# Batched pair products: one PE-summed block per tile in a transposed layout, a new MLP schedule, and paced first-tile loads

A Trainium2 kernel in raw Bass, reviewed for correctness before it was run.

## The reference

~~~python
import numpy as np
import jax
import jax.numpy as jnp
def _softmax(x, axis=-1):
    return jax.nn.softmax(x, axis=axis)
def _gelu(x):
    return jax.nn.gelu(x, approximate=True)
def _silu(x):
    return jax.nn.silu(x)
def _sigmoid(x):
    return jax.nn.sigmoid(x)
def _layernorm(x, axis=-1, eps=1e-05):
    m = jnp.mean(x, axis=axis, keepdims=True)
    v = jnp.var(x, axis=axis, keepdims=True)
    return (x - m) / jnp.sqrt(v + eps)
def _scatter_add(tgt, idx, src, axis=0):
    return tgt.at[idx].add(src)
def _segment_sum(src, seg, n):
    return jax.ops.segment_sum(src, seg, n)
kernel_name = 'mk_dlrm_tower_d1_rec_r8_17b2c2'
def setup_inputs(seed: int=0):
    np.random.seed(seed)
    _w = jnp.asarray
    def _rec_inputs():
        import jax
        import jax.numpy as jnp
        _tk = jax.random.key(seed)
        dense_ctx = jax.random.normal(jax.random.fold_in(_tk, 190), (2048, 16), jnp.float32)
        ids = jnp.stack([jax.random.randint(jax.random.fold_in(_tk, 200 + f), (2048,), 0, v, jnp.int32) for f, v in enumerate([1000, 125000, 12500, 1250, 12500, 125000, 1000, 12500, 125000, 1000, 1000, 1250, 12500, 12500, 1250, 1000, 1250, 12500, 1250, 12500, 1000, 1000, 1000, 12500, 1250, 1250, 1250, 1000, 1250, 1000, 1000, 1000])], axis=1)
        tbl_0 = 0.05 * jax.random.normal(jax.random.fold_in(_tk, 500 + 0), (1000, 64), jnp.float32)
        tbl_1 = 0.05 * jax.random.normal(jax.random.fold_in(_tk, 500 + 1), (125000, 64), jnp.float32)
        tbl_2 = 0.05 * jax.random.normal(jax.random.fold_in(_tk, 500 + 2), (12500, 64), jnp.float32)
        tbl_3 = 0.05 * jax.random.normal(jax.random.fold_in(_tk, 500 + 3), (1250, 64), jnp.float32)
        tbl_4 = 0.05 * jax.random.normal(jax.random.fold_in(_tk, 500 + 4), (12500, 64), jnp.float32)
        tbl_5 = 0.05 * jax.random.normal(jax.random.fold_in(_tk, 500 + 5), (125000, 64), jnp.float32)
        tbl_6 = 0.05 * jax.random.normal(jax.random.fold_in(_tk, 500 + 6), (1000, 64), jnp.float32)
        tbl_7 = 0.05 * jax.random.normal(jax.random.fold_in(_tk, 500 + 7), (12500, 64), jnp.float32)
        tbl_8 = 0.05 * jax.random.normal(jax.random.fold_in(_tk, 500 + 8), (125000, 64), jnp.float32)
        tbl_9 = 0.05 * jax.random.normal(jax.random.fold_in(_tk, 500 + 9), (1000, 64), jnp.float32)
        tbl_10 = 0.05 * jax.random.normal(jax.random.fold_in(_tk, 500 + 10), (1000, 64), jnp.float32)
        tbl_11 = 0.05 * jax.random.normal(jax.random.fold_in(_tk, 500 + 11), (1250, 64), jnp.float32)
        tbl_12 = 0.05 * jax.random.normal(jax.random.fold_in(_tk, 500 + 12), (12500, 64), jnp.float32)
        tbl_13 = 0.05 * jax.random.normal(jax.random.fold_in(_tk, 500 + 13), (12500, 64), jnp.float32)
        tbl_14 = 0.05 * jax.random.normal(jax.random.fold_in(_tk, 500 + 14), (1250, 64), jnp.float32)
        tbl_15 = 0.05 * jax.random.normal(jax.random.fold_in(_tk, 500 + 15), (1000, 64), jnp.float32)
        tbl_16 = 0.05 * jax.random.normal(jax.random.fold_in(_tk, 500 + 16), (1250, 64), jnp.float32)
        tbl_17 = 0.05 * jax.random.normal(jax.random.fold_in(_tk, 500 + 17), (12500, 64), jnp.float32)
        tbl_18 = 0.05 * jax.random.normal(jax.random.fold_in(_tk, 500 + 18), (1250, 64), jnp.float32)
        tbl_19 = 0.05 * jax.random.normal(jax.random.fold_in(_tk, 500 + 19), (12500, 64), jnp.float32)
        tbl_20 = 0.05 * jax.random.normal(jax.random.fold_in(_tk, 500 + 20), (1000, 64), jnp.float32)
        tbl_21 = 0.05 * jax.random.normal(jax.random.fold_in(_tk, 500 + 21), (1000, 64), jnp.float32)
        tbl_22 = 0.05 * jax.random.normal(jax.random.fold_in(_tk, 500 + 22), (1000, 64), jnp.float32)
        tbl_23 = 0.05 * jax.random.normal(jax.random.fold_in(_tk, 500 + 23), (12500, 64), jnp.float32)
        tbl_24 = 0.05 * jax.random.normal(jax.random.fold_in(_tk, 500 + 24), (1250, 64), jnp.float32)
        tbl_25 = 0.05 * jax.random.normal(jax.random.fold_in(_tk, 500 + 25), (1250, 64), jnp.float32)
        tbl_26 = 0.05 * jax.random.normal(jax.random.fold_in(_tk, 500 + 26), (1250, 64), jnp.float32)
        tbl_27 = 0.05 * jax.random.normal(jax.random.fold_in(_tk, 500 + 27), (1000, 64), jnp.float32)
        tbl_28 = 0.05 * jax.random.normal(jax.random.fold_in(_tk, 500 + 28), (1250, 64), jnp.float32)
        tbl_29 = 0.05 * jax.random.normal(jax.random.fold_in(_tk, 500 + 29), (1000, 64), jnp.float32)
        tbl_30 = 0.05 * jax.random.normal(jax.random.fold_in(_tk, 500 + 30), (1000, 64), jnp.float32)
        tbl_31 = 0.05 * jax.random.normal(jax.random.fold_in(_tk, 500 + 31), (1000, 64), jnp.float32)
        _rk = jax.random.fold_in(_tk, 7)
        W_top1 = 0.0441942 * jax.random.normal(jax.random.fold_in(_tk, 801), (512, 512), jnp.float32)
        W_top2 = 0.0441942 * jax.random.normal(jax.random.fold_in(_tk, 802), (512, 256), jnp.float32)
        W_top3 = 0.0625 * jax.random.normal(jax.random.fold_in(_tk, 803), (256, 1), jnp.float32)
        b_top1 = jnp.zeros((512,), jnp.float32)
        b_top2 = jnp.zeros((256,), jnp.float32)
        return (dense_ctx, ids, tbl_0, tbl_1, tbl_2, tbl_3, tbl_4, tbl_5, tbl_6, tbl_7, tbl_8, tbl_9, tbl_10, tbl_11, tbl_12, tbl_13, tbl_14, tbl_15, tbl_16, tbl_17, tbl_18, tbl_19, tbl_20, tbl_21, tbl_22, tbl_23, tbl_24, tbl_25, tbl_26, tbl_27, tbl_28, tbl_29, tbl_30, tbl_31, W_top1, b_top1, W_top2, b_top2, W_top3)
    dense_ctx, ids, tbl_0, tbl_1, tbl_2, tbl_3, tbl_4, tbl_5, tbl_6, tbl_7, tbl_8, tbl_9, tbl_10, tbl_11, tbl_12, tbl_13, tbl_14, tbl_15, tbl_16, tbl_17, tbl_18, tbl_19, tbl_20, tbl_21, tbl_22, tbl_23, tbl_24, tbl_25, tbl_26, tbl_27, tbl_28, tbl_29, tbl_30, tbl_31, W_top1, b_top1, W_top2, b_top2, W_top3 = _rec_inputs()
    def _L0_rec_setup():
        import jax, jax.numpy as jnp
        import numpy as np
        B = 256
        NUM_FIELDS = 32
        EMBED = 64
        P = NUM_FIELDS * (NUM_FIELDS - 1) // 2
        _ROW, _COL = np.triu_indices(NUM_FIELDS, k=1)
        ROW_IDX = jnp.asarray(_ROW, dtype=jnp.int32)
        COL_IDX = jnp.asarray(_COL, dtype=jnp.int32)
        key = jax.random.key(seed)
        k1, k2 = jax.random.split(key)
        emb_inputs = jax.random.normal(k1, (B, NUM_FIELDS, EMBED), dtype=jnp.float32)
        fan_in = P * EMBED
        fan_out = EMBED
        std = float(np.sqrt(2.0 / (fan_in + fan_out)))
        kernel = jax.random.normal(k2, (EMBED, P, EMBED), dtype=jnp.float32) * std
        return {'emb_inputs': emb_inputs, 'kernel': kernel}
    _L0_rec_all = _L0_rec_setup()
    _L0_rec_in = {k: v for k, v in _L0_rec_all.items() if k in ('kernel',)}
    del _L0_rec_all
    return {'dense_ctx': dense_ctx, 'ids': ids, 'tbl_0': tbl_0, 'tbl_1': tbl_1, 'tbl_2': tbl_2, 'tbl_3': tbl_3, 'tbl_4': tbl_4, 'tbl_5': tbl_5, 'tbl_6': tbl_6, 'tbl_7': tbl_7, 'tbl_8': tbl_8, 'tbl_9': tbl_9, 'tbl_10': tbl_10, 'tbl_11': tbl_11, 'tbl_12': tbl_12, 'tbl_13': tbl_13, 'tbl_14': tbl_14, 'tbl_15': tbl_15, 'tbl_16': tbl_16, 'tbl_17': tbl_17, 'tbl_18': tbl_18, 'tbl_19': tbl_19, 'tbl_20': tbl_20, 'tbl_21': tbl_21, 'tbl_22': tbl_22, 'tbl_23': tbl_23, 'tbl_24': tbl_24, 'tbl_25': tbl_25, 'tbl_26': tbl_26, 'tbl_27': tbl_27, 'tbl_28': tbl_28, 'tbl_29': tbl_29, 'tbl_30': tbl_30, 'tbl_31': tbl_31, 'W_top1': W_top1, 'b_top1': b_top1, 'W_top2': W_top2, 'b_top2': b_top2, 'W_top3': W_top3, 'L0_rec_kernel': _L0_rec_in['kernel']}
def reference(dense_ctx, ids, tbl_0, tbl_1, tbl_2, tbl_3, tbl_4, tbl_5, tbl_6, tbl_7, tbl_8, tbl_9, tbl_10, tbl_11, tbl_12, tbl_13, tbl_14, tbl_15, tbl_16, tbl_17, tbl_18, tbl_19, tbl_20, tbl_21, tbl_22, tbl_23, tbl_24, tbl_25, tbl_26, tbl_27, tbl_28, tbl_29, tbl_30, tbl_31, W_top1, b_top1, W_top2, b_top2, W_top3, L0_rec_kernel):
    import jax
    import jax.numpy as jnp
    def _L0_rec_ref(emb_inputs, kernel):
        import jax, jax.numpy as jnp
        import numpy as np
        B = 256
        NUM_FIELDS = 32
        EMBED = 64
        P = NUM_FIELDS * (NUM_FIELDS - 1) // 2
        _ROW, _COL = np.triu_indices(NUM_FIELDS, k=1)
        ROW_IDX = jnp.asarray(_ROW, dtype=jnp.int32)
        COL_IDX = jnp.asarray(_COL, dtype=jnp.int32)
        p = emb_inputs[:, ROW_IDX]
        q = emb_inputs[:, COL_IDX]
        return jnp.einsum('bne,hne,bnh->bn', p, kernel, q)
    e = jnp.stack([tbl_0[ids[:, 0]], tbl_1[ids[:, 1]], tbl_2[ids[:, 2]], tbl_3[ids[:, 3]], tbl_4[ids[:, 4]], tbl_5[ids[:, 5]], tbl_6[ids[:, 6]], tbl_7[ids[:, 7]], tbl_8[ids[:, 8]], tbl_9[ids[:, 9]], tbl_10[ids[:, 10]], tbl_11[ids[:, 11]], tbl_12[ids[:, 12]], tbl_13[ids[:, 13]], tbl_14[ids[:, 14]], tbl_15[ids[:, 15]], tbl_16[ids[:, 16]], tbl_17[ids[:, 17]], tbl_18[ids[:, 18]], tbl_19[ids[:, 19]], tbl_20[ids[:, 20]], tbl_21[ids[:, 21]], tbl_22[ids[:, 22]], tbl_23[ids[:, 23]], tbl_24[ids[:, 24]], tbl_25[ids[:, 25]], tbl_26[ids[:, 26]], tbl_27[ids[:, 27]], tbl_28[ids[:, 28]], tbl_29[ids[:, 29]], tbl_30[ids[:, 30]], tbl_31[ids[:, 31]]], axis=1)
    z = _L0_rec_ref(e, L0_rec_kernel)
    z = z.reshape(z.shape[0], -1)
    h = jnp.concatenate([z, dense_ctx], axis=1)
    h = jnp.maximum(h @ W_top1 + b_top1, 0.0)
    h = jnp.maximum(h @ W_top2 + b_top2, 0.0)
    y = h @ W_top3
    return y
_drawn_inputs = setup_inputs
def setup_inputs(seed=0):
    import zlib
    import numpy as np
    out = dict(_drawn_inputs(seed))
    spreads = {'b_top1': (0.0, 0.1), 'b_top2': (0.0, 0.1)}
    factors = {'tbl_0': 8.0,
     'tbl_1': 8.0,
     'tbl_2': 8.0,
     'tbl_3': 8.0,
     'tbl_4': 8.0,
     'tbl_5': 8.0,
     'tbl_6': 8.0,
     'tbl_7': 8.0,
     'tbl_8': 8.0,
     'tbl_9': 8.0,
     'tbl_10': 8.0,
     'tbl_11': 8.0,
     'tbl_12': 8.0,
     'tbl_13': 8.0,
     'tbl_14': 8.0,
     'tbl_15': 8.0,
     'tbl_16': 8.0,
     'tbl_17': 8.0,
     'tbl_18': 8.0,
     'tbl_19': 8.0,
     'tbl_20': 8.0,
     'tbl_21': 8.0,
     'tbl_22': 8.0,
     'tbl_23': 8.0,
     'tbl_24': 8.0,
     'tbl_25': 8.0,
     'tbl_26': 8.0,
     'tbl_27': 8.0,
     'tbl_28': 8.0,
     'tbl_29': 8.0,
     'tbl_30': 8.0,
     'tbl_31': 8.0,
     'L0_rec_kernel': 8.0}
    for name, (base, spread) in spreads.items():
        noise = np.random.default_rng([zlib.crc32(name.encode()), seed]).standard_normal(out[name].shape)
        drawn = base * np.exp(spread * noise) if base else spread * noise
        out[name] = jnp.asarray(drawn.astype(out[name].dtype))
    for name, factor in factors.items():
        out[name] = (out[name] * factor).astype(out[name].dtype)
    return out
~~~

## The kernel before

This version passed the check below.

~~~python
from contextlib import ExitStack
import concourse.bass as bass
from concourse import mybir
ALU = mybir.AluOpType
ACT = mybir.ActivationFunctionType
AX_X = mybir.AxisListType.X
F32 = mybir.dt.float32
I32 = mybir.dt.int32
U32 = mybir.dt.uint32
P = 128
BANK = 512
GF = 8
GS = GF // 2
T_RING = 3
SHARED_RING = 4
PAIRS = 128
CHUNKS = {3: range(0, 16), 6: range(16, 32), 9: range(32, 48), 12: range(48, 64)}
EVAC_AFTER = 2
TR_STEP = (-4, 2, 10, 20)
Z_STEP = 6
MLP_STEP = {("l1", 0): (1, 14), ("l1", 1): (1, 16), ("l1", 2): (1, 19), ("l1", 3): (1, 21),
            ("l2", 0): (1, 24), ("l2", 1): (1, 31), ("l3", 0): (2, 4)}
LAST_STEP = {("l1", 0): 14, ("l1", 1): 16, ("l1", 2): 18, ("l1", 3): 21, ("l2", 0): 23, ("l2", 1): 26, ("l3", 0): 29}
def plan(fields):
    slots = []
    for h in range(fields // GF):
        for g in range(h):
            for a in range(GS * g, GS * g + GS):
                right = range(GF * h, GF * h + GF)
                slots.append((("cross", g, h, a), [[(2 * a + x, j) for j in right] for x in (0, 1)]))
        f = [GF * h + x for x in range(GF)]
        slots.append((("first", h, h, None),
                      [[(f[x], j) for j in f[2:8]] + [(f[4 + x], j) for j in f[6:8]] for x in (0, 1)]))
        slots.append((("second", h, h, None),
                      [[(f[2], j) for j in f[4:8]] + [(f[0], f[1]), (f[4], f[5])],
                       [(f[3], j) for j in f[4:8]] + [(f[3], f[2]), (f[7], f[6])]]))
    return slots
def runs(pairs):
    out = []
    for m, (i, _) in enumerate(pairs):
        if out and out[-1][0] == i:
            out[-1][2] += 1
        else:
            out.append([i, m, 1])
    return out
def z_columns(size, dense):
    half, at, columns = len(size) // 2, 0, {}
    for s in range(1, len(size), 2):
        columns[s] = at
        at += size[s]
    at += dense
    for s in [*range(half, 2 * half, 2), *range(0, half, 2)]:
        columns[s] = at
        at += size[s]
    return columns
def dlrm_tower(nc, dense, ids, tables, W1, b1, W2, b2, W3, KT, out):
    B, DC = dense.shape
    NF = len(tables)
    D = tables[0].shape[1]
    H1, H2 = W2.shape
    TILES = B // P
    NP = NF * (NF - 1) // 2
    GROUPS = NF // GF
    KC = W1.shape[0] // P
    M1, M2 = H1 // P, H2 // P
    SLOTS = plan(NF)
    NS = len(SLOTS)
    SIZE = [len(halves[0]) + len(halves[1]) for _, halves in SLOTS]
    K_AT = [sum(SIZE[:s]) for s in range(NS)]
    Z_AT = z_columns(SIZE, DC)
    DENSE_AT = 2 * P - DC
    assert Z_AT[NS // 2] == 2 * P and Z_AT[0] == 3 * P and all(SIZE[s] == 2 * GF for s in range(0, NS, 2))
    assert sum(SIZE) == NP and NP + DC == KC * P and 2 * D == P and TILES % 2 == 0
    STEPS = TILES * NS
    first_left = [min(s for s, (k, _) in enumerate(SLOTS) if k[1] == g) for g in range(GROUPS)]
    first_right = [min(s for s, (k, _) in enumerate(SLOTS) if k[2] == g) for g in range(GROUPS)]
    last_right = [max(s for s, (k, _) in enumerate(SLOTS) if k[2] == g) for g in range(GROUPS)]
    MLPS = [(2 * x, 2 * x + 1) for x in range(TILES // 2 - 1)] + [(TILES - 2,), (TILES - 1,)]
    def batch(t, s):
        b = s // (NS // 2)
        return b if s % 2 == 0 and (b == 0 or t < TILES - 1) else None
    SHARED = [(t, s) for t in range(TILES) for s in range(NS) if batch(t, s) is None]
    shared_at = {x: n for n, x in enumerate(SHARED)}
    BATCHES = [(t, b) for t in range(TILES) for b in (0, 1) if b == 0 or t < TILES - 1]
    batch_at = {x: n for n, x in enumerate(BATCHES)}
    batch_end = [NS * t + NS // 2 * b + NS // 2 - 2 for t, b in BATCHES]
    chunk_at = {end + lag: (n, hs) for n, end in enumerate(batch_end) for lag, hs in CHUNKS.items()}
    evac_at = {end + max(CHUNKS) + EVAC_AFTER: n for n, end in enumerate(batch_end)}
    def shared_until(t):
        return sum(tt <= t for tt, _ in SHARED)
    uses = []
    for t in range(TILES):
        for g in range(GROUPS):
            uses.append((max(-1, NS * t + TR_STEP[g]), "tr", t, g))
        if t < TILES - 1:
            uses.append((NS * (t + 1) + Z_STEP, "z", t, 0))
    for x, tiles in enumerate(MLPS[:-1]):
        steps = LAST_STEP if len(tiles) == 1 else MLP_STEP
        for (what, m), at in steps.items():
            at = NS * (tiles[-1] + at[0]) + at[1] if len(tiles) == 2 else NS * (TILES - 1) + at
            uses.append((at, what, x, m))
    uses.sort(key=lambda x: x[0])
    ordinal = {use[1:]: n for n, use in enumerate(uses)}
    uses_at = {}
    for n, (at, *use) in enumerate(uses):
        uses_at.setdefault(at, []).append((n, *use))
    ctx = ExitStack()
    with ctx:
        def sb(name, shape, dt):
            return ctx.enter_context(nc.sbuf_tensor(name, shape, dt))
        def sem(name):
            return ctx.enter_context(nc.semaphore(name))
        kst = sb("kst", [P, NP * D // 2], F32)
        E = sb("E", [P, 2, NF, D], F32)
        eT = sb("eT", [P, NF // 2, P], F32)
        prod = sb("prod", [P, SHARED_RING, 2 * BANK], F32)
        prod_b = sb("prod_b", [P, 2, PAIRS, D], F32)
        z = sb("z", [P, 2, KC * P], F32)
        zT = sb("zT", [P, KC, 2 * P], F32)
        h1T = sb("h1T", [P, M1, 2 * P], F32)
        h2T = sb("h2T", [P, M2, 2 * P], F32)
        w1 = sb("w1", [P, KC, H1], F32)
        w2 = sb("w2", [P, M1, H2], F32)
        w3 = sb("w3", [P, M2], F32)
        b1c = sb("b1c", [P, M1], F32)
        b2c = sb("b2c", [P, M2], F32)
        ident = sb("ident", [P, P], F32)
        idx = sb("idx", [P, TILES, NF], I32)
        y = sb("y", [1, B], F32)
        T = ctx.enter_context(nc.psum_tensor("T", [P, T_RING, 2 * BANK], F32))
        psE = ctx.enter_context(nc.psum_tensor("psE", [P, BANK], F32))
        psZ = ctx.enter_context(nc.psum_tensor("psZ", [P, BANK], F32))
        idx_first = sem("idx_first")
        idx_rest = sem("idx_rest")
        gathered = [[sem(f"gathered{u}_{g}") for g in range(GROUPS)] for u in range(2)]
        dense_in = [sem(f"dense_in{u}") for u in range(2)]
        weights_in = sem("weights_in")
        k_in = [sem(f"k_in{s}") for s in range(NS)]
        ident_0 = sem("ident_0")
        ident_1 = sem("ident_1")
        bank_full = sem("bank_full")
        bank_free = sem("bank_free")
        t_ready = sem("t_ready")
        mult_done = sem("mult_done")
        dve_reduced = sem("dve_reduced")
        act_reduced = sem("act_reduced")
        summed = sem("summed")
        z_block_out = sem("z_block_out")
        tail_pe = sem("tail_pe")
        tail_act = sem("tail_act")
        y_out = sem("y_out")
        def share(t, s):
            lone = batch(t, s ^ 1) is None
            return {16: 8, 12: 6}[SIZE[s]] if lone else {16: 5, 12: 4}[SIZE[s]]
        def k_cols(s):
            return slice(K_AT[s] * D // 2, (K_AT[s] + SIZE[s]) * D // 2)
        def place(t, s):
            return prod[:, shared_at[t, s] % SHARED_RING, :]
        def place_b(t, s):
            n = batch_at[t, batch(t, s)]
            at = s % (NS // 2) // 2 * 2 * GF
            return prod_b[:, n % 2, at:at + 2 * GF, :].rearrange("p n h -> p (n h)")
        def s_ring(t, s):
            return (NS * t + s) % T_RING
        def z_blocks(t):
            return KC - sum(b[0] == t for b in BATCHES)
        block = ctx.enter_context(nc.Block())
        @block.sync
        def _(sp):
            def load_k(s):
                sp.dma_start(kst[:, k_cols(s)], KT[:, k_cols(s)]).then_inc(k_in[s], 16)
            def load_dense(t):
                sp.dma_start(z[:, t % 2, DENSE_AT:DENSE_AT + DC], dense[bass.ts(t, P), :]).then_inc(dense_in[t % 2], 16)
            def store_y(x):
                start, size = MLPS[x][0] * P, len(MLPS[x]) * P
                sp.dma_start(out[:, start:start + size], y[:, start:start + size]).then_inc(y_out, 16)
            sp.dma_start(idx[:, 0, :], ids[0:P, :]).then_inc(idx_first, 16)
            for s in range(4):
                load_k(s)
            sp.dma_start(idx[:, 1:TILES, :], ids[P:B, :].rearrange("(t p) f -> p t f", p=P)).then_inc(idx_rest, 16)
            for s in range(4, NS):
                load_k(s)
            load_dense(0)
            load_dense(1)
            sp.dma_start(w1[:, :, :], W1.rearrange("(k p) m -> p k m", p=P)).then_inc(weights_in, 16)
            sp.dma_start(w2[:, :, :], W2.rearrange("(k p) m -> p k m", p=P)).then_inc(weights_in, 16)
            sp.dma_start(w3[:, :], W3).then_inc(weights_in, 16)
            sp.dma_start(b1c[:, :], b1).then_inc(weights_in, 16)
            sp.dma_start(b2c[:, :], b2).then_inc(weights_in, 16)
            for t in range(TILES):
                if t >= 1 and t + 1 < TILES:
                    sp.wait_ge(bank_full, ordinal["z", t - 1, 0] + 1)
                    load_dense(t + 1)
                for x, tiles in enumerate(MLPS[:-1]):
                    if ordinal["l3", x, 0] < ordinal.get(("z", t, 0), len(uses)) and (
                            t == 0 or ordinal["l3", x, 0] >= ordinal["z", t - 1, 0]):
                        sp.wait_ge(bank_free, ordinal["l3", x, 0] + 1)
                        store_y(x)
            sp.wait_ge(tail_act, 2 + M1 + M2)
            store_y(len(MLPS) - 1)
            sp.wait_ge(y_out, 16 * len(MLPS))
        @block.gpsimd
        def _(pool):
            def gather(t, f):
                u, g = t % 2, f // GF
                if t == 0 and f == 0:
                    pool.wait_ge(idx_first, 16)
                if t == 1 and f == 0:
                    pool.wait_ge(idx_rest, 16)
                if t >= 1 and NS * (t - 1) + f > 0:
                    pool.wait_ge(mult_done, NS * (t - 1) + f)
                nc.gpsimd.indirect_dma_start(
                    out=E[:, u, f, :], out_offset=None, in_=tables[f],
                    in_offset=bass.IndirectOffsetOnAxis(ap=idx[:, t, f:f + 1].bitcast(U32), axis=0),
                ).then_inc(gathered[u][g], 16)
            nc.gpsimd.memset(ident[:, :], 0.0).then_inc(ident_0, 1)
            for f in range(GF):
                gather(0, f)
            pool.wait_ge(ident_0, 1)
            nc.gpsimd.affine_select(out=ident[:, :], in_=ident[:, :], compare_op=ALU.not_equal, fill=1.0,
                                    base=0, pattern=[[-1, P]], channel_multiplier=1).then_inc(ident_1, 1)
            for f in range(GF, NF):
                gather(0, f)
            for t in range(1, TILES):
                for f in range(NF):
                    gather(t, f)
        @block.scalar
        def _(act):
            def evacuate(n, what, x, m):
                act.wait_ge(bank_full, n + 1)
                if what == "tr":
                    last = nc.scalar.activation(eT[:, GS * m:GS * m + GS, :], psE[:, :].rearrange("p (a b) -> p a b", b=P), ACT.Copy)
                elif what == "z":
                    at = x % 2 * P if x < TILES - 2 else 0
                    k = z_blocks(x)
                    last = nc.scalar.activation(zT[:, 0:k, at:at + P], psE[:, 0:k * P].rearrange("p (k b) -> p k b", b=P), ACT.Copy)
                else:
                    size = len(MLPS[x]) * P
                    if what == "l1":
                        last = nc.scalar.activation(h1T[:, m, 0:size], psE[:, 0:size], ACT.Relu, bias=b1c[:, m:m + 1])
                    elif what == "l2":
                        last = nc.scalar.activation(h2T[:, m, 0:size], psE[:, 0:size], ACT.Relu, bias=b2c[:, m:m + 1])
                    else:
                        last = nc.scalar.activation(y[:, MLPS[x][0] * P:MLPS[x][0] * P + size], psE[0:1, 0:size], ACT.Copy)
                last.then_inc(bank_free, 1)
            def evacuate_block(n):
                t, b = BATCHES[n]
                at = t % 2 * P if t < TILES - 2 else 0
                act.wait_ge(summed, n + 1)
                nc.scalar.activation(zT[:, KC - 1 - b, at:at + P], psZ[:, 0:P], ACT.Copy).then_inc(z_block_out, 1)
            def reduce(t, s):
                act.wait_ge(mult_done, NS * t + s + 1)
                if (t, s - 1) not in shared_at and s == 1 and t >= 2:
                    act.wait_ge(bank_full, ordinal["z", t - 2, 0] + 1)
                for m in range(share(t, s), SIZE[s]):
                    x = place(t, s)[:, m * D:(m + 1) * D]
                    last = nc.scalar.activation(x, x, ACT.Copy, accum_out=z[:, t % 2, Z_AT[s] + m:Z_AT[s] + m + 1])
                last.then_inc(act_reduced, 1)
            for n, *use in uses_at.get(-1, []):
                evacuate(n, *use)
            first_layer = True
            for t in range(TILES):
                for s in range(NS):
                    for n, what, x, m in uses_at.get(NS * t + s + 1, []):
                        if what == "l1" and first_layer:
                            act.wait_ge(weights_in, 5 * 16)
                            first_layer = False
                        evacuate(n, what, x, m)
                    if NS * t + s == 0:
                        for n, *use in uses_at.get(0, []):
                            evacuate(n, *use)
                    if NS * t + s in evac_at:
                        evacuate_block(evac_at[NS * t + s])
                    if (t, s) in shared_at:
                        reduce(t, s)
            act.wait_ge(tail_pe, 1)
            k = z_blocks(TILES - 1)
            nc.scalar.activation(zT[:, 0:k, 0:P], psE[:, 0:k * P].rearrange("p (k b) -> p k b", b=P), ACT.Copy).then_inc(tail_act, 1)
            for m in range(M1):
                act.wait_ge(tail_pe, 2 + m)
                nc.scalar.activation(h1T[:, m, 0:P], T[:, m // 2, m % 2 * BANK:m % 2 * BANK + P], ACT.Relu,
                                     bias=b1c[:, m:m + 1]).then_inc(tail_act, 1)
            for m in range(M2):
                act.wait_ge(tail_pe, 2 + M1 + m)
                nc.scalar.activation(h2T[:, m, 0:P], T[:, 2, m * BANK:m * BANK + P], ACT.Relu,
                                     bias=b2c[:, m:m + 1]).then_inc(tail_act, 1)
            act.wait_ge(tail_pe, 2 + M1 + M2)
            nc.scalar.activation(y[:, B - P:B], psE[0:1, 0:P], ACT.Copy).then_inc(tail_act, 1)
        @block.vector
        def _(dve):
            def multiply(t, s):
                (kind, g, h, _), _ = SLOTS[s]
                u, w = t % 2, SIZE[s] // 2 * D
                if s == first_right[h]:
                    dve.wait_ge(gathered[u][h], 16 * GF * (t // 2 + 1))
                dve.wait_ge(t_ready, NS * t + s + 1)
                if (t, s) in shared_at:
                    before = shared_at[t, s] - SHARED_RING + 1
                    if before > 0:
                        dve.wait_ge(act_reduced, before)
                        dve.wait_ge(dve_reduced, before)
                    p = place(t, s)[:, 0:2 * w].rearrange("p (x c) -> p x c", x=2)
                else:
                    n = batch_at[t, batch(t, s)]
                    if n >= 2 and s % (NS // 2) == 0:
                        dve.wait_ge(summed, n - 1)
                    p = place_b(t, s).rearrange("p (x c) -> p x c", x=2)
                ts = T[:, s_ring(t, s), :].rearrange("p (x c) -> p x c", x=2)
                right = E[:, u, GF * h:GF * h + GF, :]
                def twice(a, c):
                    return right[:, a:c, :].rearrange("p f h -> p (f h)").unsqueeze(1).broadcast_to([P, 2, (c - a) * D])
                if kind == "cross":
                    last = nc.vector.tensor_tensor(p, ts, twice(0, GF), ALU.mult)
                elif kind == "first":
                    nc.vector.tensor_tensor(p[:, :, 0:6 * D], ts[:, :, 0:6 * D], twice(2, 8), ALU.mult)
                    last = nc.vector.tensor_tensor(p[:, :, 6 * D:w], ts[:, :, 6 * D:w], twice(6, 8), ALU.mult)
                else:
                    nc.vector.tensor_tensor(p[:, :, 0:4 * D], ts[:, :, 0:4 * D], twice(4, 8), ALU.mult)
                    last = nc.vector.tensor_tensor(
                        p[:, :, 4 * D:w].rearrange("p x (k h) -> p x k h", h=D), ts[:, :, 4 * D:w].rearrange("p x (k h) -> p x k h", h=D),
                        right.rearrange("p (k f) h -> p f k h", k=2)[:, 1:3, :, :], ALU.mult)
                last.then_inc(mult_done, 1)
            def reduce(t, s):
                k = share(t, s)
                dve.wait_ge(mult_done, NS * t + s + 1)
                nc.vector.tensor_reduce(z[:, t % 2, Z_AT[s]:Z_AT[s] + k], place(t, s)[:, 0:k * D].rearrange("p (n h) -> p n h", h=D),
                                        AX_X, ALU.add).then_inc(dve_reduced, 1)
            for at in range(STEPS + 1):
                t, s = at // NS, at % NS
                if at < STEPS:
                    multiply(t, s)
                    if s == 0 and t >= 2:
                        dve.wait_ge(bank_full, ordinal["z", t - 2, 0] + 1)
                if at >= 1 and ((at - 1) // NS, (at - 1) % NS) in shared_at:
                    reduce((at - 1) // NS, (at - 1) % NS)
        @block.tensor
        def _(pe):
            def transpose_group(t, g):
                pe.wait_ge(gathered[t % 2][g], 16 * GF * (t // 2 + 1))
                for a in range(GS):
                    f = GF * g + 2 * a
                    last = nc.tensor.transpose(psE[:, a * P:(a + 1) * P], E[:, t % 2, f:f + 2, :].rearrange("p f h -> p (f h)"), ident[:, :])
                last.then_inc(bank_full, 1)
            def transpose_z(t):
                pe.wait_ge(dve_reduced, shared_until(t))
                pe.wait_ge(act_reduced, shared_until(t))
                pe.wait_ge(dense_in[t % 2], 16 * (t // 2 + 1))
                for k in range(z_blocks(t)):
                    last = nc.tensor.transpose(psE[:, k * P:(k + 1) * P], z[:, t % 2, k * P:(k + 1) * P], ident[:, :])
                return last
            def layer(o, w, src, blocks):
                for k in range(blocks):
                    last = nc.tensor.matmul(o, w(k), src[:, k, :], start=(k == 0), stop=(k == blocks - 1))
                return last
            def dense_layer(what, m, size, o):
                if what == "l1":
                    return layer(o, lambda k: w1[:, k, m * P:(m + 1) * P], zT[:, :, 0:size], KC)
                if what == "l2":
                    return layer(o, lambda k: w2[:, k, m * P:(m + 1) * P], h1T[:, :, 0:size], M1)
                return layer(o[0:1], lambda k: w3[:, k:k + 1], h2T[:, :, 0:size], M2)
            def use_bank(n, what, x, m):
                if n > 0:
                    pe.wait_ge(bank_free, n)
                if what == "tr":
                    transpose_group(x, m)
                elif what == "z":
                    transpose_z(x).then_inc(bank_full, 1)
                else:
                    if what == "l1" and x == 0 and m == 0:
                        pe.wait_ge(weights_in, 5 * 16)
                    if what == "l1" and m == 0:
                        pe.wait_ge(z_block_out, 1 + max(batch_at[b] for b in BATCHES if b[0] in MLPS[x]))
                    size = len(MLPS[x]) * P
                    dense_layer(what, m, size, psE[:, 0:size]).then_inc(bank_full, 1)
            def products(t, s):
                (kind, g, h, _), halves = SLOTS[s]
                if t == 0:
                    pe.wait_ge(k_in[s], 16)
                if s == first_left[g]:
                    pe.wait_ge(bank_free, ordinal["tr", t, g] + 1)
                if kind != "cross":
                    pe.wait_ge(bank_free, ordinal["tr", t, h] + 1)
                if NS * t + s >= T_RING:
                    pe.wait_ge(mult_done, NS * t + s - T_RING + 1)
                parts = [runs(half) for half in halves]
                order = [(x, *part) for both in zip(*parts) for x, part in enumerate(both)]
                order += [(x, *part) for x in (0, 1) for part in parts[x][min(map(len, parts)):]]
                at = K_AT[s] * D // 2
                for x, i, m, w in order:
                    rows = slice(x * D, x * D + D)
                    assert i % 2 == x
                    last = nc.tensor.matmul(T[:, s_ring(t, s), x * BANK + m * D:x * BANK + (m + w) * D],
                                            eT[rows, i // 2, :], kst[rows, at + m * D:at + (m + w) * D], start=True, stop=True)
                last.then_inc(t_ready, 1)
            def sum_chunk(n, hs):
                if hs.start == 0:
                    pe.wait_ge(mult_done, batch_end[n] + 1)
                    if n > 0:
                        pe.wait_ge(z_block_out, n)
                for h in hs:
                    last = nc.tensor.matmul(psZ[:, 0:P], prod_b[:, n % 2, :, h], ident[:, :], is_transpose=True,
                                            start=(h == 0), stop=(h == D - 1))
                if hs.stop == D:
                    last.then_inc(summed, 1)
            pe.wait_ge(ident_1, 1)
            for n, *use in uses_at.get(-1, []):
                use_bank(n, *use)
            for at in range(STEPS):
                products(at // NS, at % NS)
                for n, *use in uses_at.get(at, []):
                    use_bank(n, *use)
                if at in chunk_at:
                    sum_chunk(*chunk_at[at])
            pe.wait_ge(bank_free, len(uses))
            transpose_z(TILES - 1).then_inc(tail_pe, 1)
            pe.wait_ge(tail_act, 1)
            pe.wait_ge(z_block_out, len(BATCHES))
            for m in range(M1):
                dense_layer("l1", m, P, T[:, m // 2, m % 2 * BANK:m % 2 * BANK + P]).then_inc(tail_pe, 1)
            pe.wait_ge(tail_act, 1 + M1)
            for m in range(M2):
                dense_layer("l2", m, P, T[:, 2, m * BANK:m * BANK + P]).then_inc(tail_pe, 1)
            pe.wait_ge(tail_act, 1 + M1 + M2)
            dense_layer("l3", 0, P, psE[:, 0:P]).then_inc(tail_pe, 1)
def kernel(**inputs):
    import numpy as np
    import concourse.bacc as bacc
    from concourse.bass_utils import run_bass_kernel_spmd
    nc = bacc.Bacc("TRN2", target_bir_lowering=False, num_devices=1)
    arrays = {}
    def given(name, a):
        a = np.ascontiguousarray(a)
        arrays[name] = a
        return nc.dram_tensor(name, a.shape, mybir.dt.from_np(a.dtype), kind="ExternalInput").ap()
    fields = inputs["ids"].shape[1]
    args = [given(n, inputs[n]) for n in ("dense_ctx", "ids")]
    args.append([given(f"tbl_{f}", inputs[f"tbl_{f}"]) for f in range(fields)])
    def number(i, j):
        i, j = min(i, j), max(i, j)
        return i * (fields - 1) - i * (i - 1) // 2 + j - i - 1
    slots = plan(fields)
    W1 = np.asarray(inputs["W_top1"])
    pairs = W1.shape[0] - inputs["dense_ctx"].shape[1]
    columns = z_columns([len(halves[0]) + len(halves[1]) for _, halves in slots], W1.shape[0] - pairs)
    rows = np.full(W1.shape[0], -1)
    for s, (_, halves) in enumerate(slots):
        for m, (i, j) in enumerate(halves[0] + halves[1]):
            rows[columns[s] + m] = number(i, j)
    rows[rows < 0] = np.arange(pairs, W1.shape[0])
    args += [given("W_top1", W1[rows]), given("b_top1", np.asarray(inputs["b_top1"]).reshape(-1, P).T),
             given("W_top2", inputs["W_top2"]), given("b_top2", np.asarray(inputs["b_top2"]).reshape(-1, P).T),
             given("W_top3", np.asarray(inputs["W_top3"]).reshape(-1, P).T)]
    k = np.asarray(inputs["L0_rec_kernel"])
    rows = [np.concatenate([k[:, number(i, j), :].T if i < j else k[:, number(i, j), :]
                            for _, halves in slots for i, j in halves[x]], axis=1) for x in (0, 1)]
    args.append(given("K_T", np.concatenate(rows, axis=0)))
    batch = inputs["ids"].shape[0]
    out = nc.dram_tensor("y_out_dram", (1, batch), F32, kind="ExternalOutput").ap()
    dlrm_tower(nc, *args, out)
    r = run_bass_kernel_spmd(nc, [arrays], core_ids=[0])
    return r.results[0]["y_out_dram"].reshape(batch, 1)
~~~

## The change

The change leaves only every fourth slot out of the shared reduce path and lets TensorE sum those 128 pairs once per tile, in place of two half-tile batches. `prod_b` becomes `[P, 2, D, PAIRS]`, so each accumulating transpose reads a contiguous 128-column stationary operand. The MLP layers and sum chunks are spread over later steps, and the last tile's block is summed in one chunk. At start-up the kernel loads K group by group behind the first tile's gathers, and short GpSimd memsets space those gathers out.

~~~diff
--- before.py
+++ after.py
@@ -13,15 +13,19 @@
 GS = GF // 2
 T_RING = 3
 SHARED_RING = 4
 PAIRS = 128
-CHUNKS = {3: range(0, 16), 6: range(16, 32), 9: range(32, 48), 12: range(48, 64)}
+EVERY = 4
+CHUNKS = {4: range(0, 16), 8: range(16, 32), 12: range(32, 48), 16: range(48, 64)}
+LAST_CHUNKS = {3: range(0, 64)}
 EVAC_AFTER = 2
+PAUSE_AFTER = 4
 TR_STEP = (-4, 2, 10, 20)
 Z_STEP = 6
-MLP_STEP = {("l1", 0): (1, 14), ("l1", 1): (1, 16), ("l1", 2): (1, 19), ("l1", 3): (1, 21),
-            ("l2", 0): (1, 24), ("l2", 1): (1, 31), ("l3", 0): (2, 4)}
-LAST_STEP = {("l1", 0): 14, ("l1", 1): 16, ("l1", 2): 18, ("l1", 3): 21, ("l2", 0): 23, ("l2", 1): 26, ("l3", 0): 29}
+MLP_STEP = {("l1", 0): (1, 17), ("l1", 1): (1, 21), ("l1", 2): (1, 24), ("l1", 3): (1, 29),
+            ("l2", 0): (2, 16), ("l2", 1): (2, 21), ("l3", 0): (2, 25)}
+BEFORE_LAST_STEP = MLP_STEP | {("l2", 0): (2, 0), ("l2", 1): (2, 4), ("l3", 0): (2, 8)}
+LAST_STEP = {("l1", 0): 17, ("l1", 1): 19, ("l1", 2): 21, ("l1", 3): 23, ("l2", 0): 25, ("l2", 1): 27, ("l3", 0): 30}
 def plan(fields):
     slots = []
     for h in range(fields // GF):
         for g in range(h):
@@ -43,14 +47,15 @@
         else:
             out.append([i, m, 1])
     return out
 def z_columns(size, dense):
-    half, at, columns = len(size) // 2, 0, {}
-    for s in range(1, len(size), 2):
-        columns[s] = at
-        at += size[s]
+    at, columns = 0, {}
+    for s in range(len(size)):
+        if s % EVERY:
+            columns[s] = at
+            at += size[s]
     at += dense
-    for s in [*range(half, 2 * half, 2), *range(0, half, 2)]:
+    for s in range(0, len(size), EVERY):
         columns[s] = at
         at += size[s]
     return columns
 def dlrm_tower(nc, dense, ids, tables, W1, b1, W2, b2, W3, KT, out):
@@ -67,36 +72,31 @@
     NS = len(SLOTS)
     SIZE = [len(halves[0]) + len(halves[1]) for _, halves in SLOTS]
     K_AT = [sum(SIZE[:s]) for s in range(NS)]
     Z_AT = z_columns(SIZE, DC)
-    DENSE_AT = 2 * P - DC
-    assert Z_AT[NS // 2] == 2 * P and Z_AT[0] == 3 * P and all(SIZE[s] == 2 * GF for s in range(0, NS, 2))
+    DENSE_AT = (KC - 1) * P - DC
+    assert Z_AT[0] == (KC - 1) * P and sum(SIZE[::EVERY]) == PAIRS and all(x == 2 * GF for x in SIZE[::EVERY])
     assert sum(SIZE) == NP and NP + DC == KC * P and 2 * D == P and TILES % 2 == 0
     STEPS = TILES * NS
     first_left = [min(s for s, (k, _) in enumerate(SLOTS) if k[1] == g) for g in range(GROUPS)]
     first_right = [min(s for s, (k, _) in enumerate(SLOTS) if k[2] == g) for g in range(GROUPS)]
     last_right = [max(s for s, (k, _) in enumerate(SLOTS) if k[2] == g) for g in range(GROUPS)]
     MLPS = [(2 * x, 2 * x + 1) for x in range(TILES // 2 - 1)] + [(TILES - 2,), (TILES - 1,)]
-    def batch(t, s):
-        b = s // (NS // 2)
-        return b if s % 2 == 0 and (b == 0 or t < TILES - 1) else None
-    SHARED = [(t, s) for t in range(TILES) for s in range(NS) if batch(t, s) is None]
+    SHARED = [(t, s) for t in range(TILES) for s in range(NS) if s % EVERY]
     shared_at = {x: n for n, x in enumerate(SHARED)}
-    BATCHES = [(t, b) for t in range(TILES) for b in (0, 1) if b == 0 or t < TILES - 1]
-    batch_at = {x: n for n, x in enumerate(BATCHES)}
-    batch_end = [NS * t + NS // 2 * b + NS // 2 - 2 for t, b in BATCHES]
-    chunk_at = {end + lag: (n, hs) for n, end in enumerate(batch_end) for lag, hs in CHUNKS.items()}
-    evac_at = {end + max(CHUNKS) + EVAC_AFTER: n for n, end in enumerate(batch_end)}
-    def shared_until(t):
-        return sum(tt <= t for tt, _ in SHARED)
+    shared_tile = len(SHARED) // TILES
+    batch_end = [NS * t + NS - EVERY for t in range(TILES)]
+    chunk_at = {end + lag: (t, hs) for t, end in enumerate(batch_end)
+                for lag, hs in (LAST_CHUNKS if t == TILES - 1 else CHUNKS).items()}
+    evac_at = {end + max(CHUNKS) + EVAC_AFTER: t for t, end in enumerate(batch_end)}
     uses = []
     for t in range(TILES):
         for g in range(GROUPS):
             uses.append((max(-1, NS * t + TR_STEP[g]), "tr", t, g))
         if t < TILES - 1:
             uses.append((NS * (t + 1) + Z_STEP, "z", t, 0))
     for x, tiles in enumerate(MLPS[:-1]):
-        steps = LAST_STEP if len(tiles) == 1 else MLP_STEP
+        steps = LAST_STEP if len(tiles) == 1 else BEFORE_LAST_STEP if len(MLPS[x + 1]) == 1 else MLP_STEP
         for (what, m), at in steps.items():
             at = NS * (tiles[-1] + at[0]) + at[1] if len(tiles) == 2 else NS * (TILES - 1) + at
             uses.append((at, what, x, m))
     uses.sort(key=lambda x: x[0])
@@ -113,9 +113,9 @@
         kst = sb("kst", [P, NP * D // 2], F32)
         E = sb("E", [P, 2, NF, D], F32)
         eT = sb("eT", [P, NF // 2, P], F32)
         prod = sb("prod", [P, SHARED_RING, 2 * BANK], F32)
-        prod_b = sb("prod_b", [P, 2, PAIRS, D], F32)
+        prod_b = sb("prod_b", [P, 2, D, PAIRS], F32)
         z = sb("z", [P, 2, KC * P], F32)
         zT = sb("zT", [P, KC, 2 * P], F32)
         h1T = sb("h1T", [P, M1, 2 * P], F32)
         h2T = sb("h2T", [P, M2, 2 * P], F32)
@@ -126,8 +126,9 @@
         b2c = sb("b2c", [P, M2], F32)
         ident = sb("ident", [P, P], F32)
         idx = sb("idx", [P, TILES, NF], I32)
         y = sb("y", [1, B], F32)
+        pause = sb("pause", [P, BANK], F32)
         T = ctx.enter_context(nc.psum_tensor("T", [P, T_RING, 2 * BANK], F32))
         psE = ctx.enter_context(nc.psum_tensor("psE", [P, BANK], F32))
         psZ = ctx.enter_context(nc.psum_tensor("psZ", [P, BANK], F32))
         idx_first = sem("idx_first")
@@ -137,8 +138,9 @@
         weights_in = sem("weights_in")
         k_in = [sem(f"k_in{s}") for s in range(NS)]
         ident_0 = sem("ident_0")
         ident_1 = sem("ident_1")
+        paused = sem("paused")
         bank_full = sem("bank_full")
         bank_free = sem("bank_free")
         t_ready = sem("t_ready")
         mult_done = sem("mult_done")
@@ -148,23 +150,21 @@
         z_block_out = sem("z_block_out")
         tail_pe = sem("tail_pe")
         tail_act = sem("tail_act")
         y_out = sem("y_out")
-        def share(t, s):
-            lone = batch(t, s ^ 1) is None
-            return {16: 8, 12: 6}[SIZE[s]] if lone else {16: 5, 12: 4}[SIZE[s]]
+        def share(s):
+            return {16: 7 if s % 8 == 2 else 8, 12: 5}[SIZE[s]]
         def k_cols(s):
             return slice(K_AT[s] * D // 2, (K_AT[s] + SIZE[s]) * D // 2)
         def place(t, s):
             return prod[:, shared_at[t, s] % SHARED_RING, :]
-        def place_b(t, s):
-            n = batch_at[t, batch(t, s)]
-            at = s % (NS // 2) // 2 * 2 * GF
-            return prod_b[:, n % 2, at:at + 2 * GF, :].rearrange("p n h -> p (n h)")
+        def by_pair(t, s):
+            if s % EVERY:
+                return place(t, s)[:, 0:SIZE[s] * D].rearrange("p (x m h) -> p x m h", x=2, h=D)
+            at = s // EVERY * 2 * GF
+            return prod_b[:, t % 2, :, at:at + 2 * GF].rearrange("p h (x m) -> p x m h", x=2)
         def s_ring(t, s):
             return (NS * t + s) % T_RING
-        def z_blocks(t):
-            return KC - sum(b[0] == t for b in BATCHES)
         block = ctx.enter_context(nc.Block())
         @block.sync
         def _(sp):
             def load_k(s):
@@ -174,13 +174,16 @@
             def store_y(x):
                 start, size = MLPS[x][0] * P, len(MLPS[x]) * P
                 sp.dma_start(out[:, start:start + size], y[:, start:start + size]).then_inc(y_out, 16)
             sp.dma_start(idx[:, 0, :], ids[0:P, :]).then_inc(idx_first, 16)
-            for s in range(4):
+            for s in range(first_right[1]):
                 load_k(s)
-            sp.dma_start(idx[:, 1:TILES, :], ids[P:B, :].rearrange("(t p) f -> p t f", p=P)).then_inc(idx_rest, 16)
-            for s in range(4, NS):
-                load_k(s)
+            for g in range(1, GROUPS):
+                sp.wait_ge(gathered[0][g - 1], 16 * GF)
+                for s in range(first_right[g], last_right[g] + 1):
+                    load_k(s)
+                if g == 1:
+                    sp.dma_start(idx[:, 1:TILES, :], ids[P:B, :].rearrange("(t p) f -> p t f", p=P)).then_inc(idx_rest, 16)
             load_dense(0)
             load_dense(1)
             sp.dma_start(w1[:, :, :], W1.rearrange("(k p) m -> p k m", p=P)).then_inc(weights_in, 16)
             sp.dma_start(w2[:, :, :], W2.rearrange("(k p) m -> p k m", p=P)).then_inc(weights_in, 16)
@@ -212,16 +215,24 @@
                 nc.gpsimd.indirect_dma_start(
                     out=E[:, u, f, :], out_offset=None, in_=tables[f],
                     in_offset=bass.IndirectOffsetOnAxis(ap=idx[:, t, f:f + 1].bitcast(U32), axis=0),
                 ).then_inc(gathered[u][g], 16)
+            def keep_apart(n):
+                if n > 0:
+                    pool.wait_ge(paused, n)
+                nc.gpsimd.memset(pause[:, :], 0.0).then_inc(paused, 1)
             nc.gpsimd.memset(ident[:, :], 0.0).then_inc(ident_0, 1)
             for f in range(GF):
                 gather(0, f)
+                if f % PAUSE_AFTER == PAUSE_AFTER - 1:
+                    keep_apart(f // PAUSE_AFTER)
             pool.wait_ge(ident_0, 1)
             nc.gpsimd.affine_select(out=ident[:, :], in_=ident[:, :], compare_op=ALU.not_equal, fill=1.0,
                                     base=0, pattern=[[-1, P]], channel_multiplier=1).then_inc(ident_1, 1)
             for f in range(GF, NF):
                 gather(0, f)
+                if f % PAUSE_AFTER == PAUSE_AFTER - 1:
+                    keep_apart(f // PAUSE_AFTER)
             for t in range(1, TILES):
                 for f in range(NF):
                     gather(t, f)
         @block.scalar
@@ -231,10 +242,9 @@
                 if what == "tr":
                     last = nc.scalar.activation(eT[:, GS * m:GS * m + GS, :], psE[:, :].rearrange("p (a b) -> p a b", b=P), ACT.Copy)
                 elif what == "z":
                     at = x % 2 * P if x < TILES - 2 else 0
-                    k = z_blocks(x)
-                    last = nc.scalar.activation(zT[:, 0:k, at:at + P], psE[:, 0:k * P].rearrange("p (k b) -> p k b", b=P), ACT.Copy)
+                    last = nc.scalar.activation(zT[:, 0:KC - 1, at:at + P], psE[:, 0:(KC - 1) * P].rearrange("p (k b) -> p k b", b=P), ACT.Copy)
                 else:
                     size = len(MLPS[x]) * P
                     if what == "l1":
                         last = nc.scalar.activation(h1T[:, m, 0:size], psE[:, 0:size], ACT.Relu, bias=b1c[:, m:m + 1])
@@ -242,41 +252,40 @@
                         last = nc.scalar.activation(h2T[:, m, 0:size], psE[:, 0:size], ACT.Relu, bias=b2c[:, m:m + 1])
                     else:
                         last = nc.scalar.activation(y[:, MLPS[x][0] * P:MLPS[x][0] * P + size], psE[0:1, 0:size], ACT.Copy)
                 last.then_inc(bank_free, 1)
-            def evacuate_block(n):
-                t, b = BATCHES[n]
+            def evacuate_block(t):
                 at = t % 2 * P if t < TILES - 2 else 0
-                act.wait_ge(summed, n + 1)
-                nc.scalar.activation(zT[:, KC - 1 - b, at:at + P], psZ[:, 0:P], ACT.Copy).then_inc(z_block_out, 1)
+                act.wait_ge(summed, t + 1)
+                nc.scalar.activation(zT[:, KC - 1, at:at + P], psZ[:, 0:P], ACT.Copy).then_inc(z_block_out, 1)
             def reduce(t, s):
                 act.wait_ge(mult_done, NS * t + s + 1)
-                if (t, s - 1) not in shared_at and s == 1 and t >= 2:
+                if s == 1 and t >= 2:
                     act.wait_ge(bank_full, ordinal["z", t - 2, 0] + 1)
-                for m in range(share(t, s), SIZE[s]):
+                for m in range(share(s), SIZE[s]):
                     x = place(t, s)[:, m * D:(m + 1) * D]
                     last = nc.scalar.activation(x, x, ACT.Copy, accum_out=z[:, t % 2, Z_AT[s] + m:Z_AT[s] + m + 1])
                 last.then_inc(act_reduced, 1)
             for n, *use in uses_at.get(-1, []):
                 evacuate(n, *use)
             first_layer = True
             for t in range(TILES):
                 for s in range(NS):
+                    if NS * t + s in evac_at:
+                        evacuate_block(evac_at[NS * t + s])
                     for n, what, x, m in uses_at.get(NS * t + s + 1, []):
                         if what == "l1" and first_layer:
                             act.wait_ge(weights_in, 5 * 16)
                             first_layer = False
                         evacuate(n, what, x, m)
                     if NS * t + s == 0:
                         for n, *use in uses_at.get(0, []):
                             evacuate(n, *use)
-                    if NS * t + s in evac_at:
-                        evacuate_block(evac_at[NS * t + s])
                     if (t, s) in shared_at:
                         reduce(t, s)
             act.wait_ge(tail_pe, 1)
-            k = z_blocks(TILES - 1)
-            nc.scalar.activation(zT[:, 0:k, 0:P], psE[:, 0:k * P].rearrange("p (k b) -> p k b", b=P), ACT.Copy).then_inc(tail_act, 1)
+            nc.scalar.activation(zT[:, 0:KC - 1, 0:P], psE[:, 0:(KC - 1) * P].rearrange("p (k b) -> p k b", b=P), ACT.Copy).then_inc(tail_act, 1)
+            evacuate_block(TILES - 1)
             for m in range(M1):
                 act.wait_ge(tail_pe, 2 + m)
                 nc.scalar.activation(h1T[:, m, 0:P], T[:, m // 2, m % 2 * BANK:m % 2 * BANK + P], ACT.Relu,
                                      bias=b1c[:, m:m + 1]).then_inc(tail_act, 1)
@@ -289,40 +298,36 @@
         @block.vector
         def _(dve):
             def multiply(t, s):
                 (kind, g, h, _), _ = SLOTS[s]
-                u, w = t % 2, SIZE[s] // 2 * D
+                u = t % 2
                 if s == first_right[h]:
                     dve.wait_ge(gathered[u][h], 16 * GF * (t // 2 + 1))
                 dve.wait_ge(t_ready, NS * t + s + 1)
-                if (t, s) in shared_at:
+                if s % EVERY:
                     before = shared_at[t, s] - SHARED_RING + 1
                     if before > 0:
                         dve.wait_ge(act_reduced, before)
                         dve.wait_ge(dve_reduced, before)
-                    p = place(t, s)[:, 0:2 * w].rearrange("p (x c) -> p x c", x=2)
-                else:
-                    n = batch_at[t, batch(t, s)]
-                    if n >= 2 and s % (NS // 2) == 0:
-                        dve.wait_ge(summed, n - 1)
-                    p = place_b(t, s).rearrange("p (x c) -> p x c", x=2)
-                ts = T[:, s_ring(t, s), :].rearrange("p (x c) -> p x c", x=2)
+                elif s == 0 and t >= 2:
+                    dve.wait_ge(summed, t - 1)
+                p = by_pair(t, s)
+                ts = T[:, s_ring(t, s), :].rearrange("p (x m h) -> p x m h", x=2, h=D)
                 right = E[:, u, GF * h:GF * h + GF, :]
                 def twice(a, c):
-                    return right[:, a:c, :].rearrange("p f h -> p (f h)").unsqueeze(1).broadcast_to([P, 2, (c - a) * D])
+                    return right[:, a:c, :].unsqueeze(1).broadcast_to([P, 2, c - a, D])
                 if kind == "cross":
                     last = nc.vector.tensor_tensor(p, ts, twice(0, GF), ALU.mult)
                 elif kind == "first":
-                    nc.vector.tensor_tensor(p[:, :, 0:6 * D], ts[:, :, 0:6 * D], twice(2, 8), ALU.mult)
-                    last = nc.vector.tensor_tensor(p[:, :, 6 * D:w], ts[:, :, 6 * D:w], twice(6, 8), ALU.mult)
+                    nc.vector.tensor_tensor(p[:, :, 0:6, :], ts[:, :, 0:6, :], twice(2, 8), ALU.mult)
+                    last = nc.vector.tensor_tensor(p[:, :, 6:8, :], ts[:, :, 6:8, :], twice(6, 8), ALU.mult)
                 else:
-                    nc.vector.tensor_tensor(p[:, :, 0:4 * D], ts[:, :, 0:4 * D], twice(4, 8), ALU.mult)
-                    last = nc.vector.tensor_tensor(
-                        p[:, :, 4 * D:w].rearrange("p x (k h) -> p x k h", h=D), ts[:, :, 4 * D:w].rearrange("p x (k h) -> p x k h", h=D),
-                        right.rearrange("p (k f) h -> p f k h", k=2)[:, 1:3, :, :], ALU.mult)
+                    nc.vector.tensor_tensor(p[:, :, 0:4, :], ts[:, :, 0:4, :], twice(4, 8), ALU.mult)
+                    last = nc.vector.tensor_tensor(p[:, :, 4:6, :], ts[:, :, 4:6, :],
+                                                   right.rearrange("p (k f) h -> p f k h", k=2)[:, 1:3, :, :], ALU.mult)
                 last.then_inc(mult_done, 1)
             def reduce(t, s):
-                k = share(t, s)
+                k = share(s)
                 dve.wait_ge(mult_done, NS * t + s + 1)
                 nc.vector.tensor_reduce(z[:, t % 2, Z_AT[s]:Z_AT[s] + k], place(t, s)[:, 0:k * D].rearrange("p (n h) -> p n h", h=D),
                                         AX_X, ALU.add).then_inc(dve_reduced, 1)
             for at in range(STEPS + 1):
@@ -341,12 +346,12 @@
                     f = GF * g + 2 * a
                     last = nc.tensor.transpose(psE[:, a * P:(a + 1) * P], E[:, t % 2, f:f + 2, :].rearrange("p f h -> p (f h)"), ident[:, :])
                 last.then_inc(bank_full, 1)
             def transpose_z(t):
-                pe.wait_ge(dve_reduced, shared_until(t))
-                pe.wait_ge(act_reduced, shared_until(t))
+                pe.wait_ge(dve_reduced, shared_tile * (t + 1))
+                pe.wait_ge(act_reduced, shared_tile * (t + 1))
                 pe.wait_ge(dense_in[t % 2], 16 * (t // 2 + 1))
-                for k in range(z_blocks(t)):
+                for k in range(KC - 1):
                     last = nc.tensor.transpose(psE[:, k * P:(k + 1) * P], z[:, t % 2, k * P:(k + 1) * P], ident[:, :])
                 return last
             def layer(o, w, src, blocks):
                 for k in range(blocks):
@@ -368,9 +373,9 @@
                 else:
                     if what == "l1" and x == 0 and m == 0:
                         pe.wait_ge(weights_in, 5 * 16)
                     if what == "l1" and m == 0:
-                        pe.wait_ge(z_block_out, 1 + max(batch_at[b] for b in BATCHES if b[0] in MLPS[x]))
+                        pe.wait_ge(z_block_out, MLPS[x][-1] + 1)
                     size = len(MLPS[x]) * P
                     dense_layer(what, m, size, psE[:, 0:size]).then_inc(bank_full, 1)
             def products(t, s):
                 (kind, g, h, _), halves = SLOTS[s]
@@ -397,9 +402,9 @@
                     pe.wait_ge(mult_done, batch_end[n] + 1)
                     if n > 0:
                         pe.wait_ge(z_block_out, n)
                 for h in hs:
-                    last = nc.tensor.matmul(psZ[:, 0:P], prod_b[:, n % 2, :, h], ident[:, :], is_transpose=True,
+                    last = nc.tensor.matmul(psZ[:, 0:P], prod_b[:, n % 2, h, :], ident[:, :], is_transpose=True,
                                             start=(h == 0), stop=(h == D - 1))
                 if hs.stop == D:
                     last.then_inc(summed, 1)
             pe.wait_ge(ident_1, 1)
@@ -413,9 +418,9 @@
                     sum_chunk(*chunk_at[at])
             pe.wait_ge(bank_free, len(uses))
             transpose_z(TILES - 1).then_inc(tail_pe, 1)
             pe.wait_ge(tail_act, 1)
-            pe.wait_ge(z_block_out, len(BATCHES))
+            pe.wait_ge(z_block_out, TILES)
             for m in range(M1):
                 dense_layer("l1", m, P, T[:, m // 2, m % 2 * BANK:m % 2 * BANK + P]).then_inc(tail_pe, 1)
             pe.wait_ge(tail_act, 1 + M1)
             for m in range(M2):
~~~

## The check

The check is the build for the chip, then a run in the instruction-level simulator with its race detector on. The run must end, and the outputs must be finite and agree with the reference within bounds. The ways it can end:

A. it passes
B. a data race: two accesses to the same memory (SBUF, PSUM or DRAM) that nothing orders, a PSUM bank conflict among them
C. a semaphore race: a wait that different increments can meet, or an increment or clear that is not ordered with a wait and can change what the wait sees
D. deadlock or hang: instructions wait on each other for ever, whether the build finds the cycle, the simulator stops, or the run times out
E. NaN or inf turns up in an output or on the way
F. wrong values: finite, but they differ from the reference by more than the check allows
G. a read of memory that was never written or still holds another tile's data, or an access out of bounds
H. the build refuses the kernel: no space, an operand or instruction that the hardware rules do not allow, or a check of the builder such as low-precision accumulation
I. the chip stops the program with an error

## The review, before the run

Real sizes: NS=32, TILES=16, KC=4. The slots with `s % 4 == 0` are 0, 4, …, 28, and all hold 16 pairs. They total 128, and the other 24 slots hold 368.

**Column layout.** 368 + 16 dense columns = 384 = `Z_AT[0]`, and `DENSE_AT` = 368. `transpose_z` reads columns 0..383, all of them written. Columns 384..511 of `z` are not written or read. The host permutes W1 with the same `z_columns`, and pair `at + 8x + m` in `by_pair` matches `columns[s] + m`.

**prod_b.** DVE writes buffer `t % 2`; PE reads it in chunks at steps 32t+32, 36, 40 and 44.
- Write before read: `pe.wait_ge(mult_done, batch_end[n] + 1)` is 32t+29, which covers slot 28.
- Reuse: `dve.wait_ge(summed, t - 1)` at s=0 means tile t-2 is summed. That happened at step 32(t-1)+12, so it cannot block.
- Output access `[8,2],[1,8],[128,64]` has three free dims, as the old "second" multiply already had. All operand shapes agree, including the 6/2 and 4/2 splits.

**psZ and z_block_out.** A new sum waits `z_block_out >= n`. Evacuation is at ACT iteration 32t+46, after the last chunk at 32t+44. For tile 15 that would be 526, outside the loop, so the tail calls `evacuate_block(TILES - 1)`; its chunk is at step 511, within range. There are 16 increments against `wait_ge(z_block_out, TILES)`. The tail has no cycle: PE signals `summed` and `tail_pe` before it waits.

**zT, h1T, h2T.** The l1 steps start at s=17, after the block's evacuation at iteration 14. A pair's l1 ends at 32(2x+2)+29, before the next z at 32(2x+3)+6 and the next block write at +14. l2 at 32(2x+3)+16 and +21 precedes the next l1 at 32(2x+4)+17. The late pair's l2 and l3 at 480, 484, 488 precede the single tile's l1 at 497. Waiting on `bank_free >= n` serialises every psE use.

**Use order.** No two uses share a step: tr 28/2/10/20, z 6, MLP 16, 17, 21, 24, 25, 29; the final tile adds 0, 4, 8, 17…30. No use sits at step 0 or 1, where ACT would swap them. `store_y` still runs nine times against 16*9.

**SP waits (new).** `sp.wait_ge(gathered[0][g - 1], 16 * GF)` needs only tile 0 gathers, which wait on `idx_first` and on Pool's own earlier memsets, so there is no cycle. `idx_rest` is issued after group 0. Tile 2's gathers increment the same semaphores, but they need `mult_done >= 32`. That needs every `k_in[s]` of tile 0, and K slots 18..31 are issued after all three SP waits. Those increments are therefore ordered after the waits. All K slots load once: 0..1, 2..7, 8..17, 18..31.

**pause.** Eight memsets, each after the first waiting `paused >= n`; write-after-write is ordered. It is never read.

**Shared ring.** Index i waits for i-3 reductions on both engines. DVE has by then reduced through step at-2 and ACT trails safely. `share` splits 7/9, 8/8 or 5/7, covering every pair. `shared_tile` = 24 matches one increment per shared slot per engine.

**z reuse.** DVE waits at s=0 and ACT at s=1, the first shared slot, for `bank_full` of z(t-2).

**Tail T banks.** `dve_reduced >= 384` implies multiply 511 finished, so T is free.

**Space.** SBUF is about 209,440 bytes per partition including `pause`. The Trainium skill's SBUF page gives about 208 KiB (212,992) usable, so it fits with roughly 3.5 KB to spare. PSUM still uses exactly eight banks.

**Numerics.** The fp32 accumulating transpose already passed. Only the operand layout and the choice of slots changed.

Least trusted: the new SP waits on the reused `gathered` semaphores, then the strided `prod_b` write. Both close above.

Chances: A 0.89, B 0.03, C 0.02, D 0.02, E 0.005, F 0.015, G 0.005, H 0.015, I 0.

Forecast: A.

## The result

The version passed the check. It also gave the right result on a Trainium2 chip.

## An earlier try

An earlier version of this change deadlocked:

~~~text
DeadlockException: Deadlock detected!
simulate(): machine quiescent with 37 timeline(s) still parked — deadlock:
  core 0 I-12475: parked on DeviceAcquire { device: Engine { engine: PE, component: WAIT_STAGE }, role: OTHER, parts: DeviceParts { mask: 65535, mode: 0 } }
  core 0 I-12475: parked on SemWait { wait: SyncWait { sync_type: semaphore, id: 155, ant_name: Some("z_block_out"), wait_mode: sem_ge_imm, wait_value: Some(15), wait_reg: None }, receive_overhead_ns: 29 }
  core 0 I-12476: parked on DeviceAcquire { device: Engine { engine: PE, component: WAIT_STAGE }, role: OTHER, parts: DeviceParts { mask: 65535, mode: 0 } }
  core 0 I-12477: parked on DeviceAcquire { device: Engine { engine: PE, component: WAIT_STAGE }, role: OTHER, parts: DeviceParts { mask: 65535, mode: 0 } }
  core 0 I-12478: parked on DeviceAcquire { device: Engine { engine: PE, component: WAIT_STAGE }, role: OTHER, parts: DeviceParts { mask: 65535, mode: 0 } }
  core 0 I-12481: parked on DeviceAcquire { device: Engine { engine: PE, component: WAIT_STAGE }, role: OTHER, parts: DeviceParts { mask: 65535, mode: 0 } }
[cut]
~~~

From that version to this one:

~~~diff
--- before.py
+++ after.py
@@ -21,10 +21,10 @@
 PAUSE_AFTER = 4
 TR_STEP = (-4, 2, 10, 20)
 Z_STEP = 6
-MLP_STEP = {("l1", 0): (1, 16), ("l1", 1): (1, 20), ("l1", 2): (1, 24), ("l1", 3): (1, 29),
+MLP_STEP = {("l1", 0): (1, 17), ("l1", 1): (1, 21), ("l1", 2): (1, 24), ("l1", 3): (1, 29),
             ("l2", 0): (2, 16), ("l2", 1): (2, 21), ("l3", 0): (2, 25)}
 BEFORE_LAST_STEP = MLP_STEP | {("l2", 0): (2, 0), ("l2", 1): (2, 4), ("l3", 0): (2, 8)}
-LAST_STEP = {("l1", 0): 15, ("l1", 1): 17, ("l1", 2): 19, ("l1", 3): 22, ("l2", 0): 24, ("l2", 1): 26, ("l3", 0): 29}
+LAST_STEP = {("l1", 0): 17, ("l1", 1): 19, ("l1", 2): 21, ("l1", 3): 23, ("l2", 0): 25, ("l2", 1): 27, ("l3", 0): 30}
 def plan(fields):
     slots = []
     for h in range(fields // GF):
@@ -270,6 +270,8 @@
             first_layer = True
             for t in range(TILES):
                 for s in range(NS):
+                    if NS * t + s in evac_at:
+                        evacuate_block(evac_at[NS * t + s])
                     for n, what, x, m in uses_at.get(NS * t + s + 1, []):
                         if what == "l1" and first_layer:
                             act.wait_ge(weights_in, 5 * 16)
@@ -278,8 +280,6 @@
                     if NS * t + s == 0:
                         for n, *use in uses_at.get(0, []):
                             evacuate(n, *use)
-                    if NS * t + s in evac_at:
-                        evacuate_block(evac_at[NS * t + s])
                     if (t, s) in shared_at:
                         reduce(t, s)
             act.wait_ge(tail_pe, 1)
~~~

## Why

The earlier try decides the riskiest place, the hand-over of each tile's block between PE and ACT.

**The deadlock in the earlier try.** The single tile 14 had `("l1", 0): 15`, so its first layer stood at PE step 32·15 + 15 = 495. There PE waits in `pe.wait_ge(z_block_out, MLPS[x][-1] + 1)`, which is 15. The tool shows PE parked on `z_block_out` with `wait_value: Some(15)`. The chunk of tile 15 also waits for 15, but at step 511, later in PE's order, so the first layer's wait is the one that sticks.

The 15th increment comes from `evacuate_block(14)`, at ACT iteration 476 + 16 + 2 = 494. ACT takes a use one iteration before its PE step: `uses_at.get(NS * t + s + 1, [])`. The use at 495 therefore also fell in iteration 494, and there it stood before the block's evacuation. ACT waited in `act.wait_ge(bank_full, n + 1)` for the layer, while PE held that layer back for the block. ACT's own parked line is not among the printed lines; its side follows from the code.

**What cures it.** `LAST_STEP` now starts at 17, so ACT takes that use in iteration 496, after 494. The other edit puts `evacuate_block` ahead of the uses. In this version no use falls on a step that is 15 modulo 32, so that move changes no order against a use. By the code, either edit alone would break the cycle (not run). The pairs were at 16 in the earlier try, one iteration behind the block. PE could only reach the wait for 15 after passing their waits up to 14, so moving them to 17 was not needed to end this deadlock.

**prod_b.** PE reads after `pe.wait_ge(mult_done, batch_end[n] + 1)`, 32t + 29, which covers slot 28. DVE reuses a half after `dve.wait_ge(summed, t - 1)`, which means tile t−2 is summed. PE issues that tile's last chunk at step 32(t−1) + 12, well before step 32t. A wait for t−2 would by itself cover tiles up to t−3 only; the overwrite would then rest on other chains, such as DVE's earlier waits on `act_reduced`, which ACT signals after its own wait for that sum (not run).

**psZ and zT.** A new sum waits `pe.wait_ge(z_block_out, n)`. ACT has already waited for the previous pair's fourth l1 before it writes the next block into `zT`. Tile 15's evacuation would fall at iteration 526, past the loop, so the tail calls `evacuate_block(TILES - 1)`. Without that call the wait for 16 would never be met (not run).

**Columns.** `z_columns` gives 368 pair columns, 16 dense and 128 batched. The host orders `W1` with the same function. In a batched slot, `by_pair` places pair 8x + m at the same offset within the slot.

**SP waits.** `sp.wait_ge(gathered[0][g - 1], 16 * GF)` needs only tile 0's gathers. Tile 2's gathers need `mult_done` at 32 or more, hence K slots that SP issues after those waits. No later increment can meet them.

The evidence does not show whether the pauses, the new layout or the new schedule save time.

## On a chip

The version also gave the right result on a Trainium2 chip, so the correctness that a simulator pass leaves open was borne out in the run reported. Nothing shown gives its speed: the pauses between gathers, the contiguous reads of `prod_b` and the strided DVE writes into it have no timing here.

## The review in hindsight

The forecast was right. The step that decided it was "The l1 steps start at s=17, after the block's evacuation at iteration 14", together with the check that the tail's waits and increments agree.

That step is right, but it leaves its conversion unsaid. It sets a PE step beside an ACT iteration without saying how the two counts relate. ACT handles a use in the iteration before its step, through `uses_at.get(NS * t + s + 1, [])`, so step 17 means iteration 16 and the margin is two iterations. A start at step 15 would also have read as "after 14". In this version, where the block goes first within an iteration, that would hold by the code (not run); in the earlier try's order it is where the kernel locked up. The review saw the offset elsewhere, in its remark on steps 0 and 1, but did not state it here.

It also named the SP waits and the strided `prod_b` write as least trusted. The earlier try shows that the order of block evacuation and bank uses on ACT deserved that place. The byte total of 209,440, the slot sums and the argument about tile 2's increments hold when recounted.

## What to carry to other kernels

When a schedule is a table of steps and two engines read it with different offsets, convert every entry into each engine's own instruction order before comparing. For each wait, ask whether the engine that must signal it has, earlier in its own order, a wait that the first engine has yet to satisfy. Repeat the check for the special tables of the last tiles: in the earlier try the regular pairs got through and the table for the single tile deadlocked.
